# A change to a kernel

A Trainium2 kernel in raw Bass. Each change is traced through the code before it is run; then its result is given, and at the end why.

## The inputs

From the reference program:

~~~python
kernel_name = 'mk_flamingo_gated_d4_seqx_r8_a94af6'
~~~

The reference program's inputs, by name, type and shape:

~~~text
x: float32 [32, 128, 128]
ctx_512: float32 [32, 128, 64]
g_xattn: float32 [4]
g_ffn: float32 [4]
L0_xattn_Wq: float32 [128, 128]
L0_xattn_bq: float32 [128]
L0_xattn_Wk: float32 [64, 128]
L0_xattn_bk: float32 [128]
L0_xattn_Wv: float32 [64, 128]
L0_xattn_bv: float32 [128]
L0_xattn_Wo: float32 [128, 128]
L0_xattn_bo: float32 [128]
L0_ffn_router_weight: float32 [32, 128]
L0_ffn_e_score_bias: float32 [32]
L0_ffn_gate_up_proj: float32 [32, 128, 128]
L0_ffn_down_proj: float32 [32, 128, 64]
L0_ffn_shared_gate_w: float32 [128, 128]
L0_ffn_shared_up_w: float32 [128, 128]
L0_ffn_shared_down_w: float32 [128, 128]
L1_xattn_ln1_g: float32 [128]
L1_xattn_ln1_b: float32 [128]
L1_xattn_ln2_g: float32 [128]
L1_xattn_ln2_b: float32 [128]
L1_xattn_a1_wq: float32 [16, 128, 32]
L1_xattn_a1_wk: float32 [16, 128, 32]
L1_xattn_a1_wv: float32 [16, 128, 32]
L1_xattn_a1_li1_w: float32 [512, 128]
L1_xattn_a1_li1_b: float32 [128]
L1_xattn_a1_lnx_g: float32 [128]
L1_xattn_a1_lnx_b: float32 [128]
L1_xattn_a1_lny_g: float32 [128]
L1_xattn_a1_lny_b: float32 [128]
L1_xattn_a1_ln3_g: float32 [128]
L1_xattn_a1_ln3_b: float32 [128]
L1_xattn_a1_li2_w: float32 [128, 512]
L1_xattn_a1_li2_b: float32 [512]
L1_xattn_a1_li3_w: float32 [512, 128]
L1_xattn_a1_li3_b: float32 [128]
L1_xattn_a2_wq: float32 [16, 128, 32]
L1_xattn_a2_wk: float32 [16, 64, 32]
L1_xattn_a2_wv: float32 [16, 64, 32]
L1_xattn_a2_li1_w: float32 [512, 128]
L1_xattn_a2_li1_b: float32 [128]
L1_xattn_a2_lnx_g: float32 [128]
L1_xattn_a2_lnx_b: float32 [128]
L1_xattn_a2_lny_g: float32 [64]
L1_xattn_a2_lny_b: float32 [64]
L1_xattn_a2_ln3_g: float32 [128]
L1_xattn_a2_ln3_b: float32 [128]
L1_xattn_a2_li2_w: float32 [128, 512]
L1_xattn_a2_li2_b: float32 [512]
L1_xattn_a2_li3_w: float32 [512, 128]
L1_xattn_a2_li3_b: float32 [128]
L1_ffn_Wr: float32 [128, 8]
L1_ffn_br: float32 [8]
L1_ffn_W_up: float32 [4, 128, 341]
L1_ffn_b_up: float32 [4, 341]
L1_ffn_W_down: float32 [8, 341, 128]
L1_ffn_b_down: float32 [8, 128]
L2_xattn_Wq: float32 [128, 128]
L2_xattn_Wkv: float32 [256, 64]
L2_xattn_Wo: float32 [128, 128]
L2_ffn_wqkv: float32 [2, 128, 1536]
L2_ffn_q_scale: float32 [2, 64]
L2_ffn_k_scale: float32 [2, 64]
L2_ffn_wo: float32 [2, 512, 128]
L2_ffn_ln_g: float32 [2, 128]
L2_ffn_ln_b: float32 [2, 128]
L2_ffn_w1: float32 [2, 128, 682]
L2_ffn_b1: float32 [2, 682]
L2_ffn_w2: float32 [2, 341, 128]
L2_ffn_b2: float32 [2, 128]
L3_xattn_Wq: float32 [128, 128]
L3_xattn_bq: float32 [128]
L3_xattn_Wk: float32 [64, 128]
L3_xattn_bk: float32 [128]
L3_xattn_Wv: float32 [64, 128]
L3_xattn_bv: float32 [128]
L3_xattn_Wo: float32 [128, 128]
L3_xattn_bo: float32 [128]
L3_ffn_in_proj_w: float32 [384, 128]
L3_ffn_in_proj_b: float32 [384]
L3_ffn_out_proj_w: float32 [128, 128]
L3_ffn_out_proj_b: float32 [128]
L3_ffn_ln1_g: float32 [128]
L3_ffn_ln1_b: float32 [128]
L3_ffn_ln2_g: float32 [128]
L3_ffn_ln2_b: float32 [128]
L3_ffn_wg: float32 [128, 8]
L3_ffn_w1: float32 [8, 128, 512]
L3_ffn_b1: float32 [8, 512]
L3_ffn_w2: float32 [8, 512, 128]
L3_ffn_b2: float32 [8, 128]
~~~

## The kernel

This version passes the check below. Parts that the changes do not touch are left out, as marked.

~~~python
from contextlib import ExitStack, contextmanager
import numpy as np
import concourse.bass as bass
from concourse import mybir
ALU = mybir.AluOpType
ACT = mybir.ActivationFunctionType
AX = mybir.AxisListType
F32 = mybir.dt.float32
I32 = mybir.dt.int32
BF16 = mybir.dt.bfloat16
P = 128
TILES = 32
D = 128
CTX = 64
TOKENS = TILES * P
BANK = 512
# ... lines 17 to 27 left out
        def sb(name, shape, dtype=F32):
            return held.enter_context(nc.sbuf_tensor(nc.get_next_instruction_name() + name, shape, dtype))
# ... lines 30 to 34 left out
def spread(ap, shape):
    return ap.to_broadcast(shape)
def layer_norm(nc, const, src, width=D, t_outs=(), row_out=None, row_affine=None, loads=(), normalize=True):
    second = len(t_outs) > 1
    turned_out = bool(t_outs)
    with memory(nc) as (sb, ps):
# ... lines 41 to 47 left out
        bank = ps("turned", [P, 2, BANK])
        with stage(nc, "loaded stats_done chain std_ready xn_ready turned first_copied second_copied "
# ... lines 50 to 57 left out
            def _(dve):
# ... lines 59 to 79 left out
                with dve.Fori(0, TILES // 8) as it:
# ... lines 81 to 96 left out
                    if second:
                        for half in range(2):
# ... lines 99 to 101 left out
                            nc.vector.tensor_scalar(dst[0:width, bass.ds(bank_no * BANK, BANK)],
                                                    bank[0:width, half, :], gain, shift,
                                                    ALU.mult, ALU.add).then_inc(s["second_copied"], 1)
            @block.tensor
            def _(pe):
# ... lines 107 to 109 left out
                with pe.Fori(0, TILES // 8) as it:
                    for half in range(2):
# ... lines 112 to 119 left out
                        last.then_inc(s["turned"], 1)
            @block.scalar
            def _(act):
                act.sem_inc(s["first_copied"], 2)
                act.sem_inc(s["second_copied"], 2)
                if normalize:
                    act.wait_ge(s["chain"], 6)
                    nc.scalar.activation(std[:], work[:, 0, :], ACT.Sqrt, bias=const["eps"][:, 0:1],
                                         scale=1.0 / width).then_inc(s["std_ready"], 1)
# ... lines 129 to 143 left out
            def _(pool):
# ... lines 145 to 149 left out
                with pool.Fori(0, TILES // 8) as it:
                    for half in range(2):
# ... lines 152 to 157 left out
                        else:
                            gain, shift = row_affine
                            nc.gpsimd.tensor_tensor(rs, xs, spread(gain[:, None, :], [P, 4, width]),
                                                    ALU.mult).then_inc(s["row_scaled"], 1)
                            pool.wait_ge(s["row_scaled"], bank_no + 1)
                            nc.gpsimd.tensor_tensor(dst, rs, spread(shift[:, None, :], [P, 4, width]),
                                                    ALU.add).then_inc(s["row_done"], 1)
def attention(nc, const, *, heads, dk, kv_rows, q_src, kv_src, wq, wk, wv, scale, head_mask,
              q_bias=None, k_bias=None, v_bias=None, add_mask=None, keep_mask=None, ready=None,
              wo=None, o_bias=None, gate=None, resid=None, out=None, turned_out=None, tiles=TILES):
    steps = heads // 4
    inner = heads * dk
    groups = inner // P
    per_group = heads // groups
    v_cols = dk if keep_mask is not None else dk + 1
    per_bank = heads // 2
    with memory(nc) as (sb, ps):
        qt = sb("qt", [P, 2, inner])
        kt = sb("kt", [P, 2, inner]) if ready is None else None
        masked_k = sb("masked_k", [P, 2, heads, P])
# ... lines 178 to 187 stand in the diff
        p0 = ps("p0", [P, BANK])
        p1 = ps("p1", [P, BANK])
        sc = ps("sc", [P, 2, BANK])
        tp = ps("tp", [P, 2, BANK])
        ov = ps("ov", [P, 2, BANK])
        ov_heads = ov[:, :, 0:per_bank * v_cols].rearrange("p a (h c) -> p a h c", c=v_cols)
        def v_out(h):
            return ov[:, h // per_bank, (h % per_bank) * v_cols:(h % per_bank + 1) * v_cols]
# ... lines 196 to 203 stand in the diff
                def project_queries(t):
                    if ready is not None:
                        return
                    pe.wait_ge(s["ot_copied"], t + 1)
                    for g in range(groups):
                        last = nc.tensor.matmul(p1[:, g * P:(g + 1) * P], wq[:, g * P:(g + 1) * P], q_src(t),
                                                start=True, stop=True)
                    last.then_inc(s["q_done"], 1)
                def project_keys(t, first=False):
                    if ready is not None:
                        return
                    if wo is not None:
                        pe.wait_ge(s["y_used"], t + 1)
                    elif not first:
                        pe.wait_ge(s["v_copied"], t)
                    for g in range(groups):
                        last = nc.tensor.matmul(p0[:, g * P:(g + 1) * P], wk[:, g * P:(g + 1) * P], kv_src(t),
                                                start=True, stop=True)
                    last.then_inc(s["k_done"], 1)
                def project_values(t, u):
                    pe.wait_ge(s["kv_copied"], t + 1)
                    if ready is None:
                        pe.wait_ge(s["k_copied"], t + 1)
                    else:
                        pe.wait_ge(s["y_used"], t + 1)
                    nc.tensor.matmul(p0[:, 0:inner], kv_tile[:, u, :], wv, start=True, stop=True
                                     ).then_inc(s["v_done"], 1)
                def scores(t, u, j):
                    n = t * steps + j
                    if j == 0:
                        pe.wait_ge(s["q_copied"], t + 1)
                    pe.wait_ge(s["keys_masked"], n + 1)
                    pe.wait_ge(s["scores_used"], n + 1)
# ... lines 237 to 241 left out
                    while h < 4 * j + 4:
                        g, n_heads = h // per_group, min(4, per_group)
                        cols = slice((h - 4 * j) * P, (h - 4 * j + n_heads) * P)
                        last = nc.tensor.matmul(bank[:, cols], qt[:, u, g * P:(g + 1) * P],
                                                masked_k[:, u, h:h + n_heads, :].rearrange("p h k -> p (h k)"),
                                                start=add_mask is None, stop=True,
                                                skip_group_check=add_mask is not None)
                        h += n_heads
# ... lines 250 to 263 stand in the diff
                    pe.wait_ge(s["probs_t_ready"], n + 3)
                    if j == 0:
                        pe.wait_ge(s["v_copied"], t + 1)
                        pe.wait_ge(s["o_ready"], t + 1)
                    for i in range(4):
                        h = 4 * j + i
# ... lines 270 to 289 stand in the diff
                    if o_bias is not None:
                        last = nc.tensor.matmul(p0[:, 0:D], const["ones"][0:1, :], o_bias, start=False, stop=True)
                    last.then_inc(s["y_done"], 1)
                def pair(it, first, end):
                    for u in range(2):
                        t = it * 2 + u
                        earlier = not (first and u == 0)
# ... lines 297 to 347 stand in the diff
                scores(0, 0, 0)
                pair(0, True, False)
# ... lines 350 to 357 stand in the diff
                    n = t * steps + j
                    dve.wait_ge(s["scores_ready"], n + 1)
# ... lines 360 to 393 stand in the diff
                                            ALU.mult).then_inc(s["o_ready"], 1)
                def add_residual(t):
                    if wo is None:
                        return
                    dve.wait_ge(s["y_done"], t + 1)
                    rows = resid[:, bass.ds(t, 1), :]
                    if gate is None:
                        ins = nc.vector.tensor_tensor(out[:, bass.ds(t, 1), :], p0[:, None, 0:D], rows, ALU.add)
                    else:
                        ins = nc.vector.scalar_tensor_tensor(out=out[:, bass.ds(t, 1), :], in0=p0[:, None, 0:D],
                                                             scalar=gate, in1=rows, op0=ALU.mult, op1=ALU.add)
                    ins.then_inc(s["y_used"], 1)
                def copy_queries(t, u):
                    if ready is not None:
                        return
                    dve.wait_ge(s["q_done"], t + 1)
                    if q_bias is None:
                        ins = nc.vector.tensor_copy(qt[:, u, :], p1[:, 0:inner])
                    else:
                        ins = nc.vector.tensor_scalar(qt[:, u, :], p1[:, 0:inner], q_bias[:, 0:1], None, ALU.add)
                    ins.then_inc(s["q_copied"], 1)
                def add_value_bias(t, u):
                    if v_bias is None:
                        return
                    dve.wait_ge(s["v_done"], t + 1)
                    nc.vector.tensor_tensor(v[:, u, :, 0:dk], p0[:, 0:inner].rearrange("p (h c) -> p h c", c=dk),
                                            v_bias.rearrange("p (h c) -> p h c", c=dk),
                                            ALU.add).then_inc(s["v_copied"], 1)
                def pair(it, first, end):
                    for u in range(2):
                        t = it * 2 + u
                        earlier = not (first and u == 0)
# ... lines 426 to 461 stand in the diff
                subtract_max(0, 0, 0)
                pair(0, True, False)
# ... lines 464 to 477 stand in the diff
                def copy_turned(t):
                    act.wait_ge(s["o_turned"], t + 2)
                    if wo is None:
# ... lines 481 to 484 left out
                    ins.then_inc(s["ot_copied"], 1)
                def copy_keys(t, u):
                    if ready is not None:
                        nc.scalar.activation(qt[:, u:u + 1, :], ready[0][:, bass.ds(t, 1), :],
                                             ACT.Copy).then_inc(s["q_copied"], 1)
                        return
                    act.wait_ge(s["k_done"], t + 1)
                    if k_bias is None:
                        ins = nc.scalar.activation(kt[:, u, :], p0[:, 0:inner], ACT.Copy)
                    else:
                        ins = nc.scalar.activation(kt[:, u, :], p0[:, 0:inner], ACT.Identity, bias=k_bias[:, 0:1])
                    ins.then_inc(s["k_copied"], 1)
                def copy_values(t, u):
                    if v_bias is not None:
                        return
                    act.wait_ge(s["v_done"], t + 1)
                    nc.scalar.activation(v[:, u, :, 0:dk], p0[:, 0:inner].rearrange("p (h c) -> p h c", c=dk),
                                         ACT.Copy).then_inc(s["v_copied"], 1)
                def pair(it, first, end):
                    for u in range(2):
                        t = it * 2 + u
                        earlier = not (first and u == 0)
# ... lines 507 to 546 stand in the diff
                copy_values(0, 0)
                exponentials(0, 0, 0)
                pair(0, True, False)
                with act.Fori(1, tiles // 2 - 1) as it:
                    pair(it, False, False)
                pair(tiles // 2 - 1, False, True)
                copy_turned(tiles - 1)
            @block.gpsimd
            def _(pool):
# ... lines 556 to 563 left out
                def mask_keys(t, u, j, first=False):
                    if j == 0 and ready is None:
                        pool.wait_ge(s["k_copied"], t + 1)
                    elif j == 0 and not first:
                        pool.wait_ge(s["scores_ready"], (t - 1) * steps)
                    g = 4 * j // per_group
                    n_groups = max(1, 4 // per_group)
                    n_heads = 4 // n_groups
                    wide = [P, n_groups, n_heads, P]
                    cols = slice(g * P, (g + n_groups) * P)
                    if ready is None:
                        keys = kt[:, u, cols].rearrange("p (g k) -> p g k", k=P)
                    else:
                        keys = ready[1][:, bass.ds(t, 1), cols].rearrange("p a (g k) -> p (a g) k", k=P)
                    i = 4 * j % per_group
                    nc.gpsimd.tensor_tensor(
# ... lines 580 to 595 stand in the diff
                        following = not (end and u == 1)
# ... lines 597 to 625 stand in the diff
                pair(tiles // 2 - 1, False, True)
def rotary_rows(nc, const, *, heads, dk, src_t, wq, wk, tables, turned, tiles):
    inner = heads * dk
    groups = inner // P
    half = dk // 2
    with memory(nc) as (sb, ps):
        x_tile = sb("x_tile", [P, 2, P])
        same = sb("same", [P, 4, heads, dk])
        swap = sb("swap", [P, 4, heads, dk])
        square = sb("square", [P, 4, inner])
        length = sb("length", [P, 4, heads])
# ... lines 637 to 643 left out
        with stage(nc, "x_copied rows_done squared rotated summed clamped rooted inv_ready added_ready "
# ... lines 645 to 655 left out
            def _(pe):
# ... lines 657 to 662 left out
                def turn(t, u):
                    for i in range(2):
# ... lines 665 to 667 left out
                        for g in range(groups):
                            last = nc.tensor.transpose(turned_ps[:, 2 * u + i, g * P:(g + 1) * P],
                                                       flat[:, g * P:(g + 1) * P], const["ident"][:])
                        last.then_inc(s["turned_done"], 1)
# ... lines 672 to 838 left out
                dve.sem_inc(s["y_used"], 2)
# ... lines 840 to 873 left out
        inv = sb("inv", [P, TILES])
# ... lines 875 to 926 left out
        before = sb("before", [P, TILES])
# ... lines 928 to 999 left out
                nc.tensor.matmul(counts[:, 0:TILES * experts], const["earlier"][:], mask[:].rearrange("p t e -> p (t e)"),
                                 start=False, stop=True).then_inc(s["counted"], 1)
# ... lines 1002 to 1007 left out
        kept = sb("kept", [P, experts])
# ... lines 1009 to 1155 left out
                dve.sem_inc(s["y_used"], 2)
# ... lines 1157 to 1191 left out
    steps = TOKENS // BANK
# ... lines 1193 to 1294 left out
                pool.sem_inc(s["y_done"], 2)
# ... lines 1296 to 1327 left out
def add_all(nc, out, a, b, scale=None):
# ... lines 1329 to 1388 left out
    half = D // 2
    with memory(nc) as (sb, ps):
        bank = ps("shifted", [P, BANK])
# ... lines 1392 to 1408 left out
def project_rows(nc, const, *, src_t, weight, bias, resid, out):
    with memory(nc) as (sb, ps):
        tile = sb("tile", [P, 2, P])
        y_ps = ps("y_ps", [P, 2, BANK])
        with stage(nc, "tile_copied y_done y_used") as (block, s):
            @block.gpsimd
            def _(pool):
                pool.sem_inc(s["y_done"], 2)
# ... lines 1417 to 1421 left out
            def _(pe):
                with pe.Fori(0, TILES // 2) as it:
                    for u in range(2):
# ... lines 1425 to 1428 left out
                        nc.tensor.matmul(y_ps[:, u, 0:D], const["ones"][0:1, :], bias, start=False,
                                         stop=True).then_inc(s["y_done"], 1)
            @block.vector
            def _(dve):
                dve.sem_inc(s["y_used"], 2)
                with dve.Fori(0, TILES // 2) as it:
                    for u in range(2):
                        t = it * 2 + u
                        dve.wait_ge(s["y_done"], t + 3)
                        nc.vector.tensor_tensor(out[:, bass.ds(t, 1), :], y_ps[:, u:u + 1, 0:D],
                                                resid[:, bass.ds(t, 1), :], ALU.add).then_inc(s["y_used"], 1)
def program(nc, w, out, until=8, start=0):
    with memory(nc) as (sb, ps):
        const = dict(ident=sb("ident", [P, P]), ones=sb("ones", [P, P]), ident_bf16=sb("ident_bf16", [P, P], BF16),
                     earlier=sb("earlier", [P, P]), previous=sb("previous", [P, P]), eps=sb("eps", [P, 1]))
# ... lines 1444 to 1462 left out
        with stage(nc, "loaded eps_set gates_ready") as (block, s):
            @block.sync
            def _(sp):
                sp.dma_start(x[:], w["x"].rearrange("t p d -> p t d")).then_inc(s["loaded"], 16)
                sp.dma_start(gates[:], w["gates"]).then_inc(s["loaded"], 16)
                sp.dma_start(const["ident"][:], w["ident"]).then_inc(s["loaded"], 16)
                sp.dma_start(const["earlier"][:], w["earlier"]).then_inc(s["loaded"], 16)
# ... lines 1470 to 1483 left out
        def cross_attention(layer, gate_col, biased):
            with memory(nc) as (sb, ps):
                names = "wq wk wv wo" + (" bq bk bv bo" if biased else "")
                b, loads = buffers(sb, " ".join(f"{layer}.{n}" for n in names.split()))
# ... lines 1488 to 1494 left out
        def top_experts_layer():
            with memory(nc) as (sb, ps):
                b, loads = buffers(sb, "f0.router f0.score_bias f0.gate_w f0.up_w f0.down_w")
                probs = sb("probs", [P, TILES, 32])
# ... lines 1499 to 1511 left out
        def transformer_block_layer():
            with memory(nc) as (sb, ps):
                ctx = sb("ctx", [P, TILES, CTX])
                b, loads = buffers(sb, "x1.ln1_g x1.ln1_b x1.ln2_g x1.ln2_b")
                layer_norm(nc, const, x, row_out=h, loads=loads + [(ctx[:], w["ctx"].rearrange("t p d -> p t d"))])
                layer_norm(nc, const, h, row_out=z, row_affine=(b["ln1_g"], b["ln1_b"]))
                for a in ("a1", "a2"):
                    with memory(nc) as (sb2, _):
# ... lines 1520 to 1526 stand in the diff
                                                             (yt, v["lny_g"][:, 0:1], v["lny_b"][:, 0:1])])
                        else:
                            layer_norm(nc, const, z, t_outs=[(xt, v["lnx_g"][:, 0:1], v["lnx_b"][:, 0:1])])
                            layer_norm(nc, const, ctx, width=CTX, t_outs=[(yt, v["lny_g"][:, 0:1], v["lny_b"][:, 0:1])])
                        kv_rows = D if a == "a1" else CTX
                        attention(nc, const, heads=16, dk=32, kv_rows=kv_rows, head_mask=head_mask[:, 16:20],
                                  q_src=lambda t: tile_cols(xt, t),
                                  kv_src=lambda t: yt[0:kv_rows, bass.ds(t * P, P)],
                                  wq=v["wq"], wk=v["wk"], wv=v["wv"][:], wo=v["li1_w"], o_bias=v["li1_b"][:], scale=32 ** -0.5,
                                  keep_mask=keep if a == "a1" else None, resid=z, out=h)
# ... lines 1537 to 1543 left out
        def chosen_tokens_layer():
            experts, capacity = 8, TOKENS // 8
            with memory(nc) as (sb, ps):
                b, loads = buffers(sb, "f1.router f1.router_b f1.up_w f1.up_b f1.down_w f1.down_b")
                probs = sb("probs", [P, TILES, experts])
# ... lines 1549 to 1561 left out
        def local_transformer_layer():
            layer_norm(nc, const, x, row_out=z)
            for layer in range(2):
                with memory(nc) as (sb, ps):
                    names = "wqkv q_scale k_scale q_scale_swap k_scale_swap wo ln_g ln_b wa wg ba bg w2 b2"
                    b, loads = buffers(sb, " ".join(f"f2.{layer}.{n}" for n in names.split()))
# ... lines 1568 to 1575 left out
                    with memory(nc) as (sb2, _):
                        queries = sb2("queries", [P, TILES // 2, 512])
                        keys = spare[:].rearrange("p a (t c) -> p (a t) c", c=512)
                        for half in range(2):
                            tiles = slice(half * (TILES // 2), (half + 1) * (TILES // 2))
# ... lines 1581 to 1621 left out
                probs = sb("probs", [P, TILES, experts])
# ... lines 1623 to 1652 left out
def load_weights(nc, loads):
    with stage(nc, "loaded") as (block, s):
        @block.sync
        def _(sp):
            for dst, source in loads:
                sp.dma_start(dst, source).then_inc(s["loaded"], 16)
            sp.wait_ge(s["loaded"], 16 * len(loads))
def rotary_tables():
# ... lines 1661 to 1666 left out
    scale = np.concatenate([base[None, :] ** power[:, None]] * 2, axis=-1)
# ... lines 1668 to 1670 left out
def layout(a):
# ... lines 1672 to 1686 left out
    def swapped(v):
        return np.concatenate([v[32:], v[:32]])
    w = {}
    i, j = np.arange(P)[:, None], np.arange(P)[None, :]
# ... lines 1691 to 1697 stand in the diff
    w["rotary_tables"] = rotary_tables()
    w["x"] = a["x"]
    w["ctx"] = a["ctx_512"]
    w["ctx_t"] = np.asarray(a["ctx_512"]).reshape(TOKENS, CTX).T
# ... lines 1702 to 1788 left out
~~~

## The check

Each version is built for the chip and then run in the instruction-level simulator with its race detector on. The run must end, and the outputs must be finite and agree with the reference within bounds. A version can fail by a data race, a semaphore race, a deadlock, NaN or inf, wrong values, a read of memory that it has not written, or a refusal by the build. The simulator fills memory that was never written with NaN and refuses most reads of bytes that still belong to an earlier tile.

## Change 1, to the kernel above

~~~diff
--- before.py
+++ after.py
@@ -178,10 +178,9 @@
         kv_tile = sb("kv_tile", [kv_rows, 2, P])
         v = sb("v", [P, 2, heads, dk + 1])
         probs = sb("probs", [P, 2, BANK])
-        kept = sb("kept", [P, 2, BANK]) if keep_mask is not None else probs
         probs_t = sb("probs_t", [P, 2, BANK])
         maxes = sb("maxes", [P, 2, 4])
-        sums = sb("sums", [P, heads])
+        sums = sb("sums", [P, 2, heads])
         inv = sb("inv", [P, heads])
         o = sb("o", [P, inner])
         ot = sb("ot", [P, inner])
@@ -196,8 +195,8 @@
         def slot(u, j):
             return (u * steps + j) % 2
         with stage(nc, "const_ready kv_copied v_done q_done k_done q_copied k_copied "
-                       "v_copied keys_masked scores_ready max_ready scores_used probs_ready kept_ready probs_turned "
-                       "probs_t_ready weighed inv_ready o_ready o_turned ot_copied y_done y_used sums_ready"
+                       "v_copied keys_masked scores_ready max_ready scores_used probs_ready probs_turned "
+                       "probs_t_ready weighed inv_ready o_ready o_turned ot_copied y_done y_used"
                    ) as (block, s):
             @block.tensor
             def _(pe):
@@ -250,14 +249,11 @@
                     last.then_inc(s["scores_ready"], 1)
                 def turn_probs(t, u, j):
                     n = t * steps + j
-                    if keep_mask is None:
-                        pe.wait_ge(s["probs_ready"], n + 1)
-                    else:
-                        pe.wait_ge(s["kept_ready"], n + 3)
+                    pe.wait_ge(s["probs_ready"], n + 1)
                     pe.wait_ge(s["probs_t_ready"], n + 1)
                     for i in range(4):
                         last = nc.tensor.transpose(tp[:, slot(u, j), i * P:(i + 1) * P],
-                                                   kept[:, slot(u, j), i * P:(i + 1) * P], const["ident"][:])
+                                                   probs[:, slot(u, j), i * P:(i + 1) * P], const["ident"][:])
                     last.then_inc(s["probs_turned"], 1)
                 def weigh(t, u, j):
                     n = t * steps + j
@@ -270,20 +266,25 @@
                         last = nc.tensor.matmul(v_out(h), probs_t[:, slot(u, j), i * P:(i + 1) * P],
                                                 v[:, u, h, 0:v_cols], start=True, stop=True)
                     last.then_inc(s["weighed"], 1)
-                def turn_outputs(t, following):
+                def turn_outputs(t, following=False, last_tile=False):
                     pe.wait_ge(s["o_ready"], t + 2)
-                    if following and ready is None:
-                        pe.wait_ge(s["q_copied"], t + 2)
+                    if steps == 1 and not following:
+                        pe.wait_ge(s["ot_copied"], t + 3)
+                    if ready is None:
+                        if steps == 1 and following:
+                            pe.wait_ge(s["q_copied"], t + 3)
+                        elif not last_tile:
+                            pe.wait_ge(s["q_copied"], t + 2)
                     for c in range(groups):
                         last = nc.tensor.transpose(p1[:, c * P:(c + 1) * P], o[:, c * P:(c + 1) * P],
                                                    const["ident"][:])
                     last.then_inc(s["o_turned"], 1)
-                def project_outputs(t, following):
+                def project_outputs(t, following=False):
                     if wo is None:
                         return
                     pe.wait_ge(s["ot_copied"], t + 3)
                     if following:
-                        pe.wait_ge(s["v_copied"], t + 2)
+                        pe.wait_ge(s["v_copied"], t + 3)
                     for c in range(groups):
                         last = nc.tensor.matmul(p0[:, 0:D], ot[:, c * P:(c + 1) * P], wo[:, c, :], start=c == 0,
                                                 stop=c == groups - 1 and o_bias is None)
@@ -297,51 +298,55 @@
                         following = not (end and u == 1)
                         if steps == 4:
                             scores(t, u, 1)
+                            turn_probs(t, u, 0)
                             if earlier:
-                                turn_outputs(t - 1, True)
-                            turn_probs(t, u, 0)
+                                weigh(t - 1, 1 - u, 3)
                             scores(t, u, 2)
-                            if earlier:
-                                project_outputs(t - 1, True)
-                            if following:
-                                project_queries(t + 1)
+                            if following:
+                                project_keys(t + 1)
                             turn_probs(t, u, 1)
                             weigh(t, u, 0)
-                            if following:
-                                project_keys(t + 1)
+                            if earlier:
+                                turn_outputs(t - 1, following)
                             scores(t, u, 3)
+                            if following:
+                                project_values(t + 1, 1 - u)
                             turn_probs(t, u, 2)
+                            if following:
+                                project_queries(t + 1)
                             weigh(t, u, 1)
-                            if following:
-                                project_values(t + 1, 1 - u)
+                            if earlier:
+                                project_outputs(t - 1, following)
+                            if following:
                                 scores(t + 1, 1 - u, 0)
                             turn_probs(t, u, 3)
                             weigh(t, u, 2)
-                            weigh(t, u, 3)
                         elif steps == 2:
                             scores(t, u, 1)
-                            if earlier:
-                                turn_outputs(t - 1, True)
                             turn_probs(t, u, 0)
                             if earlier:
-                                project_outputs(t - 1, True)
+                                weigh(t - 1, 1 - u, 1)
                             if following:
                                 project_values(t + 1, 1 - u)
                                 scores(t + 1, 1 - u, 0)
+                            if earlier:
+                                turn_outputs(t - 1, following)
                             turn_probs(t, u, 1)
                             weigh(t, u, 0)
-                            weigh(t, u, 1)
+                            if earlier:
+                                project_outputs(t - 1, following)
                         else:
-                            if earlier:
-                                turn_outputs(t - 1, True)
                             if following:
                                 project_queries(t + 1)
                                 project_keys(t + 1)
                             turn_probs(t, u, 0)
+                            if earlier:
+                                weigh(t - 1, 1 - u, 0)
                             if following:
                                 project_values(t + 1, 1 - u)
                                 scores(t + 1, 1 - u, 0)
-                            weigh(t, u, 0)
+                            if earlier:
+                                turn_outputs(t - 1, following)
                 project_queries(0)
                 project_keys(0, True)
                 project_values(0, 0)
@@ -350,8 +355,9 @@
                 with pe.Fori(1, tiles // 2 - 1) as it:
                     pair(it, False, False)
                 pair(tiles // 2 - 1, False, True)
-                turn_outputs(tiles - 1, False)
-                project_outputs(tiles - 1, False)
+                weigh(tiles - 1, 1, steps - 1)
+                turn_outputs(tiles - 1, last_tile=True)
+                project_outputs(tiles - 1)
             @block.vector
             def _(dve):
                 def subtract_max(t, u, j):
@@ -360,34 +366,29 @@
                     scores = sc[:, slot(u, j), :].rearrange("p (g k) -> p g k", k=P)
                     most = maxes[:, slot(u, j), :]
                     nc.vector.tensor_reduce(most, scores, AX.X, ALU.max).then_inc(s["max_ready"], 1)
-                    if keep_mask is None:
-                        dve.wait_ge(s["probs_turned"], n + 1)
-                    else:
-                        dve.wait_ge(s["kept_ready"], n + 1)
-                        dve.wait_ge(s["sums_ready"], n + 1)
+                    dve.wait_ge(s["probs_turned"], n + 1)
                     dve.wait_ge(s["max_ready"], n + 1)
                     nc.vector.tensor_tensor(probs[:, slot(u, j), :].rearrange("p (g k) -> p g k", k=P), scores,
                                             spread(most[:, :, None], [P, 4, P]),
                                             ALU.subtract).then_inc(s["scores_used"], 1)
-                def sum_probs(t, u, j):
+                def mask_probs(t, u, j):
                     if keep_mask is None:
                         return
-                    dve.wait_ge(s["probs_ready"], t * steps + j + 1)
-                    if j == 0:
-                        dve.wait_ge(s["inv_ready"], t + 1)
-                    nc.vector.tensor_reduce(sums[:, 4 * j:4 * j + 4],
-                                            probs[:, slot(u, j), :].rearrange("p (g k) -> p g k", k=P),
-                                            AX.X, ALU.add).then_inc(s["sums_ready"], 1)
-                def normalise(t):
+                    dve.wait_ge(s["probs_turned"], t * steps + j + 3)
+                    nc.vector.tensor_tensor(probs_t[:, slot(u, j), :].rearrange("p (g k) -> p g k", k=P),
+                                            tp[:, slot(u, j), :].rearrange("p (g k) -> p g k", k=P),
+                                            spread(keep_mask[:, None, :], [P, 4, P]),
+                                            ALU.mult).then_inc(s["probs_t_ready"], 1)
+                def normalise(t, u):
                     dve.wait_ge(s["weighed"], (t + 1) * steps)
                     inv_heads = inv[:].rearrange("p (a h) -> p a h", a=2)
                     if keep_mask is None:
                         nc.vector.reciprocal(inv_heads[:, :, :, None], ov_heads[:, :, :, dk:dk + 1]
                                              ).then_inc(s["inv_ready"], 1)
                     else:
-                        dve.wait_ge(s["sums_ready"], (t + 1) * steps + 2)
-                        nc.vector.reciprocal(inv[:], sums[:]).then_inc(s["inv_ready"], 1)
-                    dve.wait_ge(s["inv_ready"], t + 2)
+                        dve.wait_ge(s["probs_ready"], (t + 1) * steps)
+                        nc.vector.reciprocal(inv[:], sums[:, u, :]).then_inc(s["inv_ready"], 1)
+                    dve.wait_ge(s["inv_ready"], t + 3)
                     dve.wait_ge(s["o_turned"], t + 1)
                     nc.vector.tensor_tensor(o[:].rearrange("p (a h c) -> p a h c", a=2, c=dk), ov_heads[:, :, :, 0:dk],
                                             spread(inv_heads[:, :, :, None], [P, 2, per_bank, dk]),
@@ -426,36 +427,42 @@
                         following = not (end and u == 1)
                         if steps == 4:
                             subtract_max(t, u, 1)
-                            sum_probs(t, u, 0)
+                            mask_probs(t, u, 0)
+                            if earlier:
+                                normalise(t - 1, 1 - u)
                             subtract_max(t, u, 2)
+                            mask_probs(t, u, 1)
+                            subtract_max(t, u, 3)
+                            if following:
+                                add_value_bias(t + 1, 1 - u)
+                                copy_queries(t + 1, 1 - u)
+                            mask_probs(t, u, 2)
+                            if following:
+                                subtract_max(t + 1, 1 - u, 0)
                             if earlier:
                                 add_residual(t - 1)
-                            if following:
-                                copy_queries(t + 1, 1 - u)
-                            sum_probs(t, u, 1)
-                            subtract_max(t, u, 3)
-                            sum_probs(t, u, 2)
-                            if following:
-                                add_value_bias(t + 1, 1 - u)
-                                subtract_max(t + 1, 1 - u, 0)
-                            sum_probs(t, u, 3)
+                            mask_probs(t, u, 3)
                         elif steps == 2:
                             subtract_max(t, u, 1)
                             if earlier:
-                                add_residual(t - 1)
+                                normalise(t - 1, 1 - u)
                             if following:
                                 add_value_bias(t + 1, 1 - u)
                                 subtract_max(t + 1, 1 - u, 0)
-                        elif following:
-                            copy_queries(t + 1, 1 - u)
-                            add_value_bias(t + 1, 1 - u)
-                            subtract_max(t + 1, 1 - u, 0)
-                        normalise(t)
-                dve.sem_inc(s["y_used"], 2)
+                            if earlier:
+                                add_residual(t - 1)
+                        else:
+                            if following:
+                                copy_queries(t + 1, 1 - u)
+                            if earlier:
+                                normalise(t - 1, 1 - u)
+                            if following:
+                                add_value_bias(t + 1, 1 - u)
+                                subtract_max(t + 1, 1 - u, 0)
+                dve.sem_inc(s["y_used"], 3)
                 dve.sem_inc(s["scores_used"], 2)
                 dve.sem_inc(s["o_ready"], 1)
-                dve.sem_inc(s["inv_ready"], 1)
-                dve.sem_inc(s["sums_ready"], 2)
+                dve.sem_inc(s["inv_ready"], 2)
                 dve.wait_ge(s["const_ready"], 1)
                 copy_queries(0, 0)
                 add_value_bias(0, 0)
@@ -464,14 +471,26 @@
                 with dve.Fori(1, tiles // 2 - 1) as it:
                     pair(it, False, False)
                 pair(tiles // 2 - 1, False, True)
+                normalise(tiles - 1, 1)
                 add_residual(tiles - 1)
             @block.scalar
             def _(act):
                 def exponentials(t, u, j):
                     act.wait_ge(s["scores_used"], t * steps + j + 3)
-                    half = probs[:, slot(u, j), :]
-                    nc.scalar.activation(half, half, ACT.Exp, scale=scale).then_inc(s["probs_ready"], 1)
+                    if keep_mask is None:
+                        half = probs[:, slot(u, j), :]
+                        nc.scalar.activation(half, half, ACT.Exp, scale=scale).then_inc(s["probs_ready"], 1)
+                        return
+                    if j == 0:
+                        act.wait_ge(s["inv_ready"], t + 1)
+                    for i in range(4):
+                        head = probs[:, slot(u, j), i * P:(i + 1) * P]
+                        last = nc.scalar.activation(head, head, ACT.Exp, scale=scale,
+                                                    accum_out=sums[:, u, 4 * j + i:4 * j + i + 1])
+                    last.then_inc(s["probs_ready"], 1)
                 def copy_probs(t, u, j):
+                    if keep_mask is not None:
+                        return
                     act.wait_ge(s["probs_turned"], t * steps + j + 3)
                     nc.scalar.activation(probs_t[:, slot(u, j), :], tp[:, slot(u, j), :],
                                          ACT.Copy).then_inc(s["probs_t_ready"], 1)
@@ -507,40 +526,41 @@
                         following = not (end and u == 1)
                         if steps == 4:
                             exponentials(t, u, 1)
+                            copy_probs(t, u, 0)
+                            exponentials(t, u, 2)
+                            if following:
+                                copy_keys(t + 1, 1 - u)
+                            copy_probs(t, u, 1)
                             if earlier:
                                 copy_turned(t - 1)
-                            copy_probs(t, u, 0)
-                            exponentials(t, u, 2)
-                            copy_probs(t, u, 1)
-                            if following:
-                                copy_keys(t + 1, 1 - u)
                             exponentials(t, u, 3)
+                            if following:
+                                copy_values(t + 1, 1 - u)
                             copy_probs(t, u, 2)
                             if following:
-                                copy_values(t + 1, 1 - u)
                                 exponentials(t + 1, 1 - u, 0)
                             copy_probs(t, u, 3)
                         elif steps == 2:
                             if following:
                                 copy_keys(t + 1, 1 - u)
                             exponentials(t, u, 1)
+                            copy_probs(t, u, 0)
+                            if following:
+                                copy_values(t + 1, 1 - u)
+                                exponentials(t + 1, 1 - u, 0)
                             if earlier:
                                 copy_turned(t - 1)
+                            copy_probs(t, u, 1)
+                        else:
+                            if following:
+                                copy_keys(t + 1, 1 - u)
                             copy_probs(t, u, 0)
                             if following:
                                 copy_values(t + 1, 1 - u)
                                 exponentials(t + 1, 1 - u, 0)
-                            copy_probs(t, u, 1)
-                        else:
                             if earlier:
                                 copy_turned(t - 1)
-                            if following:
-                                copy_keys(t + 1, 1 - u)
-                            copy_probs(t, u, 0)
-                            if following:
-                                copy_values(t + 1, 1 - u)
-                                exponentials(t + 1, 1 - u, 0)
-                act.sem_inc(s["ot_copied"], 2)
+                act.sem_inc(s["ot_copied"], 3 if steps == 1 else 2)
                 act.sem_inc(s["probs_t_ready"], 2)
                 act.wait_ge(s["const_ready"], 1)
                 copy_keys(0, 0)
@@ -580,16 +600,6 @@
                         masked_k[:, u, 4 * j:4 * j + 4, :].rearrange("p (g h) k -> p g h k", g=n_groups),
                         spread(keys[:, :, None, :], wide),
                         spread(head_mask[:, None, i:i + n_heads, None], wide), ALU.mult).then_inc(s["keys_masked"], 1)
-                def keep(t, u, j):
-                    if keep_mask is None:
-                        return
-                    n = t * steps + j
-                    pool.wait_ge(s["probs_ready"], n + 1)
-                    pool.wait_ge(s["probs_turned"], n + 1)
-                    nc.gpsimd.tensor_tensor(kept[:, slot(u, j), :].rearrange("p (g k) -> p g k", k=P),
-                                            probs[:, slot(u, j), :].rearrange("p (g k) -> p g k", k=P),
-                                            spread(keep_mask[:, None, :], [P, 4, P]),
-                                            ALU.mult).then_inc(s["kept_ready"], 1)
                 def pair(it, first, end):
                     for u in range(2):
                         t = it * 2 + u
@@ -597,29 +607,16 @@
                         second = first and u == 0
                         if following and not second:
                             copy_kv(t + 1, 1 - u)
-                        if keep_mask is not None:
-                            keep(t, u, 1)
-                            keep(t, u, 2)
-                            if following:
-                                mask_keys(t + 1, 1 - u, 0)
-                            keep(t, u, 3)
-                            if following:
-                                mask_keys(t + 1, 1 - u, 1)
-                                keep(t + 1, 1 - u, 0)
-                                mask_keys(t + 1, 1 - u, 2)
-                                mask_keys(t + 1, 1 - u, 3)
-                        elif following:
+                        if following:
                             for j in range(steps):
                                 mask_keys(t + 1, 1 - u, j, second)
                 pool.sem_inc(s["probs_turned"], 2)
-                pool.sem_inc(s["kept_ready"], 2)
                 pool.sem_inc(s["o_turned"], 1)
                 nc.gpsimd.memset(v[:], 1.0).then_inc(s["const_ready"], 1)
                 copy_kv(0, 0, True)
                 copy_kv(1, 1, True)
                 for j in range(steps):
                     mask_keys(0, 0, j, True)
-                keep(0, 0, 0)
                 pair(0, True, False)
                 with pool.Fori(1, tiles // 2 - 1) as it:
                     pair(it, False, False)
@@ -1520,7 +1517,7 @@
                         names = "wq wk wv li1_w li1_b lnx_g lnx_b lny_g lny_b ln3_g ln3_b li2_w li2_b li3_w li3_b"
                         v, loads = buffers(sb2, " ".join(f"{a}.{n}" for n in names.split()))
                         keep = sb2("keep", [P, P])
-                        loads.append((keep[:], w["later"]))
+                        loads.append((keep[:], w["keys_kept"]))
                         load_weights(nc, loads)
                         if a == "a1":
                             layer_norm(nc, const, z, t_outs=[(xt, v["lnx_g"][:, 0:1], v["lnx_b"][:, 0:1]),
@@ -1691,7 +1688,7 @@
     w["ident"] = (i == j).astype(np.float32)
     w["earlier"] = (i < j).astype(np.float32)
     w["previous"] = (i == j - 1).astype(np.float32)
-    w["later"] = (j > i).astype(np.float32)
+    w["keys_kept"] = (i > j).astype(np.float32)
     w["window_mask"] = np.tile(np.where((j <= i) & (i - j <= 64), 0.0, -1e30).astype(np.float32), (1, 4))
     w["block_mask"] = np.tile(np.where(i // 32 == j // 32, 0.0, -1e30).astype(np.float32), (1, 4))
     w["head_masks"] = np.concatenate([i // dk == np.arange(P // dk)[None, :] for dk in (8, 32, 64)], axis=1).astype(np.float32)
~~~

### Trace

1. Hunks in order.
 - Buffers: `kept` is removed; `sums` becomes `[P, 2, heads]`.
 - Semaphores: `kept_ready` and `sums_ready` go.
 - PE `turn_probs`: waits only `probs_ready`, and turns `probs`.
 - PE `turn_outputs` (p1) and `project_outputs` (p0): new thresholds on `ot_copied`, `q_copied`, `v_copied`.
 - PE `pair`: the last `weigh` of a tile moves into the next tile; projections are reordered; a tail is added.
 - DVE: `sum_probs` is replaced by `mask_probs` (tp to `probs_t`); `normalise(t, u)` is moved one tile later; initial `y_used` is 3 and `inv_ready` 2.
 - ACT: `exponentials` uses `accum_out` into `sums`; `copy_probs` is skipped under a mask; `ot_copied` starts at 3 when `steps == 1`.
 - Pool: `keep` goes with its two waits.
 - The mask input becomes `keys_kept`, `i > j`.

2. Mask meaning. Before, partition was query and column key, with `j > i`, so key > query. Now `tp` holds key on partition and query on column, and `i > j` again is key > query. The old sums came from unmasked `probs`; `accum_out` also adds before masking. The values agree. The name `keys_kept` is both written and loaded; other uses of `later` would be in left-out lines.

3. Legality. `mask_probs` on VectorE reads one PSUM tensor (`tp`) and one SBUF tensor (`keep`) and writes SBUF. The Trainium skill's PSUM page limits VectorE to one PSUM tensor input, and here there is one. The ACT accumulator writes fp32 `[P, 1]` slices, each of the 16 columns of `sums[:, u, :]` written once per tile. SBUF shrinks: `kept` frees 4096 bytes a partition and `sums` adds 64.

4. Does deferring `weigh(t-1, 1-u, 3)` let `probs_t` slot 1 be overwritten? Its next writer, (t,1), waits `probs_turned >= 4t+4`, two initial plus turns through (t,1). PE issues `weigh(t-1,…,3)` before `turn_probs(t,u,1)`, and the skill's TensorE page says matmuls start and complete in program order. Slot 0 is likewise protected: `weigh(t,0)` precedes `turn_probs(t,2)`. For steps 2, `weigh(t-1,1)` precedes turn (t,1); for steps 1, slot u is read by `weigh(t-2)` in tile t-1, before turn (t). Closed by PE order.

5. Is `v[:, 1-u]` overwritten early by tile t+1? In all three branches `project_values(t + 1, 1 - u)` follows the deferred weigh on PE, and the copy waits `v_done >= t+2`. Safe.

6. ov and o. `weigh(t,0)` waits `o_ready >= t+1`, one initial plus normalise(t-1). `normalise(t-1)` waits `weighed >= 4t`, reached by the deferred weigh, and `o_turned >= t`, met by `turn_outputs(t-2)` in tile t-1. At t=0 the initial 1 suffices; the final `normalise(31, 1)` needs `o_turned >= 32`, reached by `turn_outputs(30)`. No read of ov meets a write.

7. sums and inv. `exponentials(t,…,0)` waits `inv_ready >= t+1`: initial 2 plus t-1 reciprocals, hence normalise(t-2), the last reader of that half. t=0 and 1 pass on the initial 2. After its reciprocal, `normalise(t)` waits t+3, the exact count. It also waits `probs_ready >= 4(t+1)`, so the last head's sum is present; ACT's queue is FIFO, so the three unsignalled activations precede the signalled one.

8. p0 with steps 4. Order in tile t: keys(t+1), values(t+1), outputs(t-1). `project_keys(t+1)` waits `y_used >= t+2`; with 3 initial that is residual(t-2), the reader of the previous tile's output. Outputs(t-1) waits `v_copied >= t+2`, values(t+1). Question: at t=0, `y_used >= 2` is already true, so can keys(1) overwrite p0 while values(0) are being copied? PE has first passed `turn_probs(0,0,0)`, which needs exp(0,0,0), queued on ACT after `copy_values(0, 0)`; in the biased case `add_value_bias(0,0)` precedes `subtract_max(0,0,0)` on DVE, which feeds that exp. At t=1, turn (1,0) plays the same part for values(1). Ordered.

9. p0 at the end. In tile 31 no project_keys waits `y_used`. Outputs(30) follows turn (31,1), which needs `subtract_max(31,1)`, queued on DVE after residual(29). Outputs(31) follows `o_ready >= 33`, that is normalise(31), queued after residual(30). Both hold. For steps 2, `project_values(t+1)` waits `y_used >= t+2`, residual(t-2), with the same first-tile argument through turn (0,0) and turn (1,0).

10. p1. Steps 4: `turn_outputs(t-1)` waits `q_copied >= t+1`; `project_queries(t+1)` waits `ot_copied >= t+2`, 2 plus copy_turned(t-1). In the tail, outputs(30) has waited `ot_copied >= 33`. Steps 1: queries(t+1) needs 3 plus t-1, copy_turned(t-2); turn_outputs(t-1) needs `q_copied >= t+2`; without a following tile it needs `ot_copied >= t+2`, and at the end 34, copy_turned(30). Counts fit.

11. Deadlock, steps 4, middle tile. PE: scores 1, turn 0, weigh(t-1,3), whose copy or mask closed tile t-1. DVE then runs normalise(t-1) and subtract 2; ACT runs exp 2, copy_keys. PE turn 1, weigh 0, turn_outputs, scores 3, values; DVE runs mask 1, subtract 3, bias. turn 2 needs exp 2; queries need copy_turned, which follows copy 1. copy_queries, mask 2, weigh 1; outputs need copy_values, which follows exp 3. scores(t+1,0), turn 3; subtract(t+1,0), residual(t-1), mask 3 follow. No engine waits on something behind itself. In steps 2, subtract(t+1,0) needs scores(t+1,0), before turn_outputs; residual(t-1) needs outputs, which need copy_turned, whose predecessors on ACT are already served. Steps 1: copy_queries, normalise(t-1), then subtract(t+1,0) follow PE's order.

12. `probs_t_ready` now has an ACT initial 2 and DVE increments. The first DVE increment needs turn (0,0), which waited `>= 1`, reachable only through ACT's increment. Hence the two are ordered, and the weigh threshold n+3 is unambiguous. The remaining `probs` overwrite, `probs_turned >= n+1`, covers turn n-2, now the last reader of that slot.

13. Weighing. The riskiest new access is keys(1) into p0 with the `y_used` wait already met; `turn_probs(0,0,0)`'s `pe.wait_ge(s["probs_ready"], n + 1)` orders it behind the copy of values(0). No fault was found; the residual doubt is in the left-out lines, `copy_kv` among them. The forecast is a pass.

Verdict before the run: it passes the check (chance of passing: 83 in 100).

### Result

The version passed the check.

## Why change 1 passed

A near version failed with a data race:

~~~text
PsumBankConflict: PSUM bank conflict (core 0): PE WRITE(I-23428p1) and the earlier Activation READ(I-23428p1) both use PSUM bank 1, partitions 0-31, and nothing orders them: the earlier instruction is Activation instruction #3345 and engine PE is only synchronized with Activation instructions through #3344.
Prior Instruction I-23842 : ACT Activation wait:S[I-23451o_turned]>=31 out=[dt.float32@I-59spare_set+4212:[[8192, 128], [1, 4], [128, 32]]] in=[dt.float32@I-23428p1_set:[[512, 128], [1, 128]], 0, 1, 0] func=ActivationFunctionType.Copy  update:S[I-23452ot_copied]++1
[cut]
~~~

From that version to this one (the hunks that bear on the fault; 13 others are left out):

~~~diff
--- before.py
+++ after.py
@@ -273,4 +269,6 @@
                 def turn_outputs(t, following=False, last_tile=False):
                     pe.wait_ge(s["o_ready"], t + 2)
+                    if steps == 1 and not following:
+                        pe.wait_ge(s["ot_copied"], t + 3)
                     if ready is None:
                         if steps == 1 and following:
~~~

The riskiest place is `p1` with `steps == 1` in the final tile. In a middle tile, `turn_outputs(t - 1, following)` waits `q_copied >= t+2`. That implies `project_queries(t+1)`, which waited `ot_copied >= t+2`: 3 initial plus the copies through `copy_turned(t-2)`. In tile 31 no queries are projected, so that chain is gone.

The near version then had only `o_ready >= 32`, which is `normalise(30)` on DVE, and `q_copied >= 32`, a copy made in tile 30; neither follows `copy_turned(29)`. The message shows an ACT read of `p1` waiting `o_turned >= 31`. As `copy_turned` waits `t + 2`, this is `copy_turned(29)`. The cut message does not print the PE instruction; it is likely `turn_outputs(30)`. On ACT, tile 30 runs `exponentials(31, …)` and then `copy_turned(29)`. PE had waited for that exponential through `turn_probs(31, …)`, which fits "through #3344" against #3345.

This version adds `if steps == 1 and not following:` with `pe.wait_ge(s["ot_copied"], t + 3)`. That needs 33, three initial plus 30 copies, through `copy_turned(29)`; the tail call needs 34, through `copy_turned(30)`.

The deciding rule stands in the message and on the Trainium skill's PSUM page: two engines on one bank and quadrant must be ordered, as the hardware does not arbitrate.

The trace in hindsight. The forecast was right. Step 10 decided it: "without a following tile it needs `ot_copied >= t+2`, and at the end 34, copy_turned(30)" recounts correctly and is the line the near version lacked.

Step 3 is too wide: "SBUF shrinks: `kept` frees 4096 bytes" holds only with a mask. Without one, `kept` was `probs`, so nothing is freed and `sums` adds 4 × heads bytes. Step 1 says that `turn_probs` "waits only `probs_ready`"; its wait on `probs_t_ready` stays, and step 12 rests on it.

Step 13 names `keys(1)` as riskiest; its ordering holds, but the near fault lay in `p1`. Steps 8 to 10 leave out `p0` for steps 1 and `p1` for steps 2. The pass settles, for the simulator only, the doubt about the left-out lines, `copy_kv` among them, and other uses of `later`.

To carry over. When a pipelined loop defers work into the next tile, recount the final tile separately: a wait that orders a PSUM write only through a prefetch's own wait loses that order where the prefetch is skipped.
